# Completion waits in the GpSimd constant-setup block of a two-layer pipelined ViT kernel (patch embedding, causal attention, LoRA-MoE attention)

A Trainium2 kernel in raw Bass, reviewed for correctness before it was run.

## The reference

~~~python
import numpy as np
import jax
import jax.numpy as jnp
def _softmax(x, axis=-1):
    return jax.nn.softmax(x, axis=axis)
def _gelu(x):
    return jax.nn.gelu(x, approximate=True)
def _silu(x):
    return jax.nn.silu(x)
def _sigmoid(x):
    return jax.nn.sigmoid(x)
def _layernorm(x, axis=-1, eps=1e-05):
    m = jnp.mean(x, axis=axis, keepdims=True)
    v = jnp.var(x, axis=axis, keepdims=True)
    return (x - m) / jnp.sqrt(v + eps)
def _scatter_add(tgt, idx, src, axis=0):
    return tgt.at[idx].add(src)
def _segment_sum(src, seg, n):
    return jax.ops.segment_sum(src, seg, n)
kernel_name = 'mk_vit_tower_postln_d1_tok_img768_r4_76e0e3'
def setup_inputs(seed: int=0):
    np.random.seed(seed)
    _w = jnp.asarray
    def _rec_inputs():
        import jax
        import jax.numpy as jnp
        _rk = jax.random.key(seed)
        x = -9.25966e-05 + 0.999892 * jax.random.normal(jax.random.fold_in(_rk, 1), (64, 3, 112, 112), jnp.float32)
        return x
    x = _rec_inputs()
    def _L0_tok_setup():
        import jax, jax.numpy as jnp
        import numpy as np
        PATCH = 16
        EMBED = 192
        key = jax.random.key(seed)
        k1, k2 = jax.random.split(key)
        x = jax.random.normal(k1, (64, 3, 128, 96), dtype=jnp.float32)
        W = jax.random.normal(k2, (EMBED, 3 * PATCH * PATCH), dtype=jnp.float32) * (1.0 / np.sqrt(3 * PATCH * PATCH))
        return {'x': x, 'W': W}
    _L0_tok_all = _L0_tok_setup()
    _L0_tok_in = {k: v for k, v in _L0_tok_all.items() if k in ('W',)}
    del _L0_tok_all
    def _L0_attn_setup():
        import jax, jax.numpy as jnp
        import numpy as np
        N_HEAD = 12
        key = jax.random.key(seed)
        ks = jax.random.split(key, 6)
        B, T, C = (8, 256, 192)
        x = jax.random.normal(ks[0], (B, T, C), dtype=jnp.float32)
        w_attn = jax.random.normal(ks[1], (C, 3 * C), dtype=jnp.float32) * 0.02
        b_attn = jnp.zeros((3 * C,), dtype=jnp.float32)
        w_proj = jax.random.normal(ks[2], (C, C), dtype=jnp.float32) * 0.02
        b_proj = jnp.zeros((C,), dtype=jnp.float32)
        rel_emb = jax.random.normal(ks[3], (2 * 256 - 1, C // N_HEAD), dtype=jnp.float32) * 0.02
        return {'x': x, 'w_attn': w_attn, 'b_attn': b_attn, 'w_proj': w_proj, 'b_proj': b_proj, 'rel_emb': rel_emb}
    _L0_attn_all = _L0_attn_setup()
    _L0_attn_in = {k: v for k, v in _L0_attn_all.items() if k in ('w_attn', 'b_attn', 'w_proj', 'b_proj', 'rel_emb')}
    del _L0_attn_all
    def _L0_ffn_setup():
        import jax, jax.numpy as jnp
        import numpy as np
        DIM = 192
        NUM_HEADS = 12
        HEAD_DIM = DIM // NUM_HEADS
        SCALE = HEAD_DIM ** (-0.5)
        NUM_EXPERTS = 8
        RANK = 16
        ALPHA = 32
        TOPK = 2
        SCALING = ALPHA / RANK
        B, S = (8, 256)
        key = jax.random.key(seed)
        ks = jax.random.split(key, 12)
        d, e, r = (DIM, NUM_EXPERTS, RANK)
        inp = {'x': jax.random.normal(ks[0], (B, S, d), jnp.float32), 'Wg': jax.random.normal(ks[1], (e, d), jnp.float32) * 0.02, 'bg': jax.random.normal(ks[2], (e,), jnp.float32) * 0.02, 'Wqkv': jax.random.normal(ks[3], (3 * d, d), jnp.float32) * 0.02, 'bqkv': jax.random.normal(ks[4], (3 * d,), jnp.float32) * 0.02, 'Wproj': jax.random.normal(ks[5], (d, d), jnp.float32) * 0.02, 'bproj': jax.random.normal(ks[6], (d,), jnp.float32) * 0.02, 'A': jax.random.normal(ks[7], (e, r, d), jnp.float32) * 0.05, 'ba': jax.random.normal(ks[8], (e, r), jnp.float32) * 0.02, 'Bm': jax.random.normal(ks[9], (e, 3 * d, r), jnp.float32) * 0.05, 'bb': jax.random.normal(ks[10], (e, 3 * d), jnp.float32) * 0.02}
        return inp
    _L0_ffn_all = _L0_ffn_setup()
    _L0_ffn_in = {k: v for k, v in _L0_ffn_all.items() if k in ('Wg', 'bg', 'Wqkv', 'bqkv', 'Wproj', 'bproj', 'A', 'ba', 'Bm', 'bb')}
    del _L0_ffn_all
    return {'x': x, 'L0_tok_W': _L0_tok_in['W'], 'L0_attn_w_attn': _L0_attn_in['w_attn'], 'L0_attn_b_attn': _L0_attn_in['b_attn'], 'L0_attn_w_proj': _L0_attn_in['w_proj'], 'L0_attn_b_proj': _L0_attn_in['b_proj'], 'L0_attn_rel_emb': _L0_attn_in['rel_emb'], 'L0_ffn_Wg': _L0_ffn_in['Wg'], 'L0_ffn_bg': _L0_ffn_in['bg'], 'L0_ffn_Wqkv': _L0_ffn_in['Wqkv'], 'L0_ffn_bqkv': _L0_ffn_in['bqkv'], 'L0_ffn_Wproj': _L0_ffn_in['Wproj'], 'L0_ffn_bproj': _L0_ffn_in['bproj'], 'L0_ffn_A': _L0_ffn_in['A'], 'L0_ffn_ba': _L0_ffn_in['ba'], 'L0_ffn_Bm': _L0_ffn_in['Bm'], 'L0_ffn_bb': _L0_ffn_in['bb']}
def reference(x, L0_tok_W, L0_attn_w_attn, L0_attn_b_attn, L0_attn_w_proj, L0_attn_b_proj, L0_attn_rel_emb, L0_ffn_Wg, L0_ffn_bg, L0_ffn_Wqkv, L0_ffn_bqkv, L0_ffn_Wproj, L0_ffn_bproj, L0_ffn_A, L0_ffn_ba, L0_ffn_Bm, L0_ffn_bb):
    import jax
    import jax.numpy as jnp
    def _L0_tok_ref(x, W):
        import jax, jax.numpy as jnp
        import numpy as np
        PATCH = 16
        EMBED = 192
        B, C, H, Wd = x.shape
        p = PATCH
        hp, wp = (H // p, Wd // p)
        patches = x.reshape(B, C, hp, p, wp, p).transpose(0, 1, 2, 4, 3, 5)
        patches = patches.reshape(B, C, hp * wp, p, p).transpose(0, 2, 1, 3, 4)
        patches = patches.reshape(B, hp * wp, C * p * p)
        return jnp.einsum('bnd,ed->bne', patches, W)
    def _L0_attn_ref(x, w_attn, b_attn, w_proj, b_proj, rel_emb):
        import jax, jax.numpy as jnp
        import numpy as np
        N_HEAD = 12
        b, t, c = x.shape
        h = N_HEAD
        d = c // h
        scale = d ** (-0.5)
        qkv = x @ w_attn + b_attn
        q, k, v = jnp.split(qkv, 3, axis=-1)
        split_heads = lambda z: z.reshape(b, t, h, d).transpose(0, 2, 1, 3)
        q, k, v = map(split_heads, (q, k, v))
        q = q * scale
        scores = jnp.einsum('bhid,bhjd->bhij', q, k)
        rel = rel_emb[:t]
        rel = jnp.concatenate([jnp.zeros_like(rel[:1]), rel], axis=0)[:-1]
        scores = scores + jnp.einsum('bhid,jd->bhij', q, rel)
        causal = jnp.tril(jnp.ones((t, t), dtype=bool))
        scores = jnp.where(causal, scores, -jnp.inf)
        probs = jax.nn.softmax(scores, axis=-1)
        y = jnp.einsum('bhij,bhjd->bhid', probs, v)
        y = y.transpose(0, 2, 1, 3).reshape(b, t, c)
        return y @ w_proj + b_proj
    def _L0_ffn_ref(x, Wg, bg, Wqkv, bqkv, Wproj, bproj, A, ba, Bm, bb):
        import jax, jax.numpy as jnp
        import numpy as np
        DIM = 192
        NUM_HEADS = 12
        HEAD_DIM = DIM // NUM_HEADS
        SCALE = HEAD_DIM ** (-0.5)
        NUM_EXPERTS = 8
        RANK = 16
        ALPHA = 32
        TOPK = 2
        SCALING = ALPHA / RANK
        B, S = (8, 256)
        b, s, d = x.shape
        t = b * s
        xf = x.reshape(t, d)
        probs = jax.nn.softmax(xf @ Wg.T + bg, axis=-1)
        top_w, top_idx = jax.lax.top_k(probs, TOPK)
        combine = jnp.zeros((t, NUM_EXPERTS), x.dtype).at[jnp.arange(t)[:, None], top_idx].add(top_w)
        h = jnp.einsum('td,erd->ter', xf, A) + ba
        hw = h * combine[:, :, None]
        delta = jnp.einsum('ter,eor->to', hw, Bm) + combine @ bb
        delta = delta * SCALING
        qkv = xf @ Wqkv.T + bqkv + delta
        qkv = qkv.reshape(b, s, 3, NUM_HEADS, HEAD_DIM)
        qkv = jnp.transpose(qkv, (2, 0, 3, 1, 4))
        q, k, v = (qkv[0], qkv[1], qkv[2])
        attn = jax.nn.softmax(jnp.einsum('bhsd,bhtd->bhst', q, k) * SCALE, axis=-1)
        out = jnp.einsum('bhst,bhtd->bhsd', attn, v)
        out = jnp.transpose(out, (0, 2, 1, 3)).reshape(b, s, d)
        return out @ Wproj.T + bproj
    h = _L0_tok_ref(x, L0_tok_W)
    h = _layernorm(h + _L0_attn_ref(h, L0_attn_w_attn, L0_attn_b_attn, L0_attn_w_proj, L0_attn_b_proj, L0_attn_rel_emb), axis=-1)
    h = _layernorm(h + _L0_ffn_ref(h, L0_ffn_Wg, L0_ffn_bg, L0_ffn_Wqkv, L0_ffn_bqkv, L0_ffn_Wproj, L0_ffn_bproj, L0_ffn_A, L0_ffn_ba, L0_ffn_Bm, L0_ffn_bb), axis=-1)
    return h
_drawn_inputs = setup_inputs
def setup_inputs(seed=0):
    import zlib
    import numpy as np
    out = dict(_drawn_inputs(seed))
    spreads = {'L0_attn_b_attn': (0.0, 0.267), 'L0_attn_b_proj': (0.0, 0.1)}
    factors = {'L0_attn_rel_emb': 8.0,
     'L0_ffn_Wg': 8.0,
     'L0_ffn_bg': 8.0,
     'L0_ffn_Wqkv': 3.971,
     'L0_ffn_bqkv': 8.0,
     'L0_ffn_Wproj': 3.498,
     'L0_ffn_bproj': 21.832,
     'L0_ffn_A': 8.0,
     'L0_ffn_ba': 8.0,
     'L0_ffn_Bm': 8.0,
     'L0_ffn_bb': 8.0}
    for name, (base, spread) in spreads.items():
        noise = np.random.default_rng([zlib.crc32(name.encode()), seed]).standard_normal(out[name].shape)
        drawn = base * np.exp(spread * noise) if base else spread * noise
        out[name] = jnp.asarray(drawn.astype(out[name].dtype))
    for name, factor in factors.items():
        out[name] = (out[name] * factor).astype(out[name].dtype)
    return out
~~~

## The kernel before

This version failed with a data race:

~~~text
RaceCondition: Serialization hazard (Pool instruction with Q7 core 0 writing SBUF partitions 64-79 then Pool instruction with Q7 core 4 writing SBUF partitions 64-79): the earlier instruction is Pool instruction #12 and engine Pool is only synchronized with Pool instructions through #10 when the current instruction issues; two Q7 cores both reading, or both writing, the same 16 SBUF partitions at the same time can corrupt data and hang the Pool engine (seen on trn2 hardware). Make the Pool engine wait for the earlier instruction's completion before it issues the current one.
Earlier instruction:
I-144 :  PL TensorScalarAffineSelect out=[dt.bfloat16@causal_set+18816:[[294, 64], [1, 294]]] in=[R[Pool_val_-246811958_145], dt.bfloat16@causal_set+18816:[[294, 64], [1, 294]]] base=0 pattern=[[0, 6], [-1, 49]] channel_multiplier=1 compare_op=AluOpType.is_ge fill_value=nan 
Current instruction:
I-147 :  PL Memset out=[dt.float32@headmask_set:[[6, 96], [1, 6]]] mode=Const constant=1065353216  update:S[pool_step]++1
~~~

~~~python
from contextlib import ExitStack
from types import SimpleNamespace
import concourse.bass as bass
from concourse import mybir
F32 = mybir.dt.float32
BF16 = mybir.dt.bfloat16
U32 = mybir.dt.uint32
ALU = mybir.AluOpType
ACT = mybir.ActivationFunctionType
AX = mybir.AxisListType
def build(nc, x, tok_w, w_attn, b_attn, w_proj, b_proj, rel_emb, wg, bg, wqkv, bqkv, wproj2, bproj2,
          lora_a, lora_ba, lora_b, lora_bb, out):
    NB, CH, HI, WI = x.shape
    E, PD = tok_w.shape
    PATCH = 16
    HP, WP = HI // PATCH, WI // PATCH
    S = HP * WP
    SEQ = 2
    T = SEQ * S
    TILES = NB // SEQ
    GB = 16
    GROUPS = NB // GB
    GT = GB // SEQ
    GP = HP * GB
    H = 12
    D = E // H
    C = E // 2
    HC = H // 2
    KX = PD // 128
    NE, R, _ = lora_a.shape
    ER = NE * R
    QKV = 3 * E
    PB = 64
    PP = PB + S
    PAIRS = H // 2
    SCALE = float(D) ** -0.5
    LORA_SCALE = 32 / R
    EPS = 1e-5
    NEG = -1e30
    assert PD == KX * 128 and S <= PB and D * 2 == 32 and ER == 128 and 6 * 98 == H * S
    with ExitStack() as ctx:
        def sb(name, shape, dt=F32):
            return ctx.enter_context(nc.sbuf_tensor(name, shape, dt))
        def sem(name):
            return ctx.enter_context(nc.semaphore(name))
        ps = ctx.enter_context(nc.psum_tensor("ps", [128, 8, 512], F32))
        ident = sb("ident", [128, 128])
        ident_bf = sb("ident_bf", [128, 128], BF16)
        causal = sb("causal", [128, HC * S], BF16)
        headmask = sb("headmask", [C, HC])
        iota8i = sb("iota8i", [PP, NE], mybir.dt.int32)
        iota8 = sb("iota8", [PP, NE])
        eps_col = sb("eps_col", [T, 1])
        two_rows = sb("two_rows", [1 + NE, 1])
        tokw_raw = sb("tokw_raw", [C, 2, PD])
        xr = sb("xr", [GP, CH * WP, PATCH * PATCH])
        xr_flat = xr[0:C].rearrange("p a b -> p (a b)")
        wqkv_raw = xr_flat[:, 0:6 * E].rearrange("p (m k) -> p m k", m=6)
        wproj_raw = xr_flat[:, 6 * E:8 * E].rearrange("p (m k) -> p m k", m=2)
        bm_raw = xr_flat[:, 8 * E:8 * E + 6 * ER].rearrange("p (m e r) -> p m e r", m=6, e=NE)
        a_raw = sb("a_raw", [ER, E])
        g_raw = sb("g_raw", [NE, E])
        b6_raw = sb("b6_raw", [6, C])
        rel_raw = sb("rel_raw", [S, HC, D])
        ext_raw = sb("ext_raw", [1 + NE, QKV])
        tokw = sb("tokw", [128, KX, E])
        w1 = sb("w1", [C, 2, QKV])
        p1 = sb("p1", [C + 1, 2, E])
        b6 = sb("b6", [C, 6])
        qbias = sb("qbias", [C, 2])
        relt = sb("relt", [C, S])
        relk = sb("relk", [C, 2, S])
        w2 = sb("w2", [C + 1 + NE, 2, QKV])
        b2 = sb("b2", [ER, QKV])
        p2 = sb("p2", [C + 1, 2, E])
        lora = sb("lora", [C + 1, 2, ER + NE])
        xb = [sb(f"xb{u}", [GP, CH, PATCH * WI]) for u in range(2)]
        xt = sb("xt", [128, KX, GB * S])
        hstage = [sb(f"hstage{u}", [T, E]) for u in range(2)]
        h_all = sb("h_all", [T, TILES * E])
        ht_all = sb("ht_all", [C, TILES * 2 * T])
        def layer(n, bank):
            L = SimpleNamespace(n=n, bq=bank, bm=bank + 1, bs=bank + 2)
            L.ht = sb(f"ht{n}", [C + 1 + NE, 2, 128])
            L.qt = sb(f"qt{n}", [C, 2, T])
            L.kt = sb(f"kt{n}", [C, 2, T])
            L.kbd = sb(f"kbd{n}", [C, 2, SEQ, HC, S])
            L.vbd = sb(f"vbd{n}", [128, SEQ, E])
            L.mx = sb(f"mx{n}", [PP, H])
            L.p = sb(f"probs{n}", [PP, H, 64])
            L.sum = sb(f"sum{n}", [PP, H])
            L.rsum = sb(f"rsum{n}", [PP, H])
            L.pt = sb(f"pt{n}", [PP, PAIRS, PP])
            L.yt = sb(f"yt{n}", [C + 1, 2, T])
            L.res = sb(f"res{n}", [T, E])
            L.st = sb(f"st{n}", [T, 6])
            L.mv = sb(f"mv{n}", [T, 2])
            L.lnv = sb(f"lnv{n}", [T, 1])
            L.rstd = sb(f"rstd{n}", [T, 1])
            for name in ("ht_ready", "qk_done", "v_done", "q_ready", "k_ready", "kbd_ready", "v_ready",
                         "scores_done", "mx_ready", "sub_ready", "exp_ready", "sum_ready", "rsum_ready",
                         "p_ready", "ptr_done", "pt_ready_a", "pt_ready_b", "pv_done", "yt_ready",
                         "proj_done", "res_ready", "st_ready", "mv_ready", "lnv_ready", "rstd_ready", "ln_ready"):
                setattr_(L, name, sem(f"{name}{n}"))
            return L
        def setattr_(ns, name, value):
            ns.__dict__[name] = value
        L1 = layer(1, 0)
        L2 = layer(2, 4)
        h1s = sb("h1s", [T, E])
        o_sb = sb("o_sb", [T, E])
        hwt = sb("hwt", [ER, 128])
        nmax = sb("nmax", [PP, 1])
        ex = sb("ex", [PP, NE])
        esum = sb("esum", [PP, 1])
        resum = sb("resum", [PP, 1])
        top8 = sb("top8", [PP, 8])
        idx8 = sb("idx8", [PP, 8], U32)
        idxf = sb("idxf", [PP, 2])
        en = sb("en", [PP, NE])
        pick0 = sb("pick0", [PP, NE])
        pick1 = sb("pick1", [PP, NE])
        comb = sb("comb", [PP, 1 + NE])
        hw = sb("hw", [PP, ER])
        tokw_loaded = sem("tokw_loaded")
        weights_loaded = sem("weights_loaded")
        x_loaded = [sem(f"x_loaded{u}") for u in range(2)]
        rel_zeroed = sem("rel_zeroed")
        pool_step = sem("pool_step")
        consts_ready = sem("consts_ready")
        dve_consts = sem("dve_consts")
        prep_tr = sem("prep_tr")
        prep_act = sem("prep_act")
        prep_dve = sem("prep_dve")
        prep_extra = sem("prep_extra")
        xr_ready = sem("xr_ready")
        xtr_done = sem("xtr_done")
        xt_act = sem("xt_act")
        xt_dve = sem("xt_dve")
        emb_done = sem("emb_done")
        hstage_ready = sem("hstage_ready")
        htr_done = sem("htr_done")
        htall_ready = sem("htall_ready")
        hall_ready = sem("hall_ready")
        tr2_done = sem("tr2_done")
        lora_done = sem("lora_done")
        nmax_ready = sem("nmax_ready")
        ex_ready = sem("ex_ready")
        router_step = sem("router_step")
        hw_ready = sem("hw_ready")
        hwtr_done = sem("hwtr_done")
        hwt_ready = sem("hwt_ready")
        h1_kept = sem("h1_kept")
        out_stored = sem("out_stored")
        W_DMAS = 27
        prep = []
        for half in range(2):
            for k in range(0, KX, 3):
                prep.append(([(tokw_raw[:, half, (k + j) * 128:(k + j + 1) * 128], j * C) for j in range(3)],
                             128, 3 * C, tokw[:, k:k + 3, half * C:(half + 1) * C], 1.0))
        TOK_PREP = len(prep)
        for kc in range(2):
            for m in range(0, 6, 3):
                prep.append(([(wqkv_raw[:, m + j, kc * C:(kc + 1) * C], j * C) for j in range(3)],
                             C, 3 * C, w2[0:C, kc, m * C:(m + 3) * C], 1.0))
        for m in range(0, 6, 3):
            prep.append(([(bm_raw[:, m + j, :, :].rearrange("p e r -> p (e r)"), j * C) for j in range(3)],
                         ER, 3 * C, b2[:, m * C:(m + 3) * C], LORA_SCALE))
        for kc in range(2):
            prep.append(([(wproj_raw[:, j, kc * C:(kc + 1) * C], j * C) for j in range(2)],
                         C, 2 * C, p2[0:C, kc, :], 1.0))
            prep.append(([(a_raw[:, kc * C:(kc + 1) * C], 0), (g_raw[:, kc * C:(kc + 1) * C], ER)],
                         C, ER + NE, lora[0:C, kc, :], 1.0))
        prep.append(([(b6_raw[:, :], 0)], C, 6, b6[:, :], 1.0))
        prep.append(([(rel_raw[:, :, :].rearrange("p h d -> p (h d)"), 0)], C, S, relt[:, :], 1.0))
        N_PREP = len(prep)
        XE = 2 * WP
        def run(eng, iteration):
            for i in range(3):
                iteration(i, lambda s, i=i: i >= s)
            with eng.Fori(3, TILES) as i:
                iteration(i, lambda s: True)
            for i in range(TILES, TILES + 3):
                iteration(i, lambda s, i=i: i - s < TILES)
        def at(eng, semaphore, n):
            if not (isinstance(n, int) and n <= 0):
                eng.wait_ge(semaphore, n)
        block = ctx.enter_context(nc.Block())
        @block.sync
        def _(sp):
            def load_x(g):
                src = x[g * GB:(g + 1) * GB].rearrange("b c (h q) w -> h b c (q w)", q=PATCH)
                for hp in range(HP):
                    sp.dma_start(xb[g % 2][hp * GB:(hp + 1) * GB], src[hp]).then_inc(x_loaded[g % 2], 16)
            sp.dma_start(tokw_raw[:], tok_w.rearrange("(h p) k -> p h k", p=C)).then_inc(tokw_loaded, 16)
            load_x(0)
            def load_w(dst, src):
                sp.dma_start(dst, src).then_inc(weights_loaded, 16)
            load_w(w1[:], w_attn.rearrange("(k p) n -> p k n", p=C))
            load_w(p1[0:C], w_proj.rearrange("(k p) n -> p k n", p=C))
            load_w(p1[C:C + 1, 0, :], b_proj.unsqueeze(0))
            load_w(b6_raw[:], b_attn.rearrange("(m p) -> m p", p=C))
            sp.wait_ge(rel_zeroed, 1)
            for h in range(HC):
                load_w(rel_raw[1:S, h, :], rel_emb[0:S - 1])
            load_w(wqkv_raw, wqkv.rearrange("(m p) k -> p m k", p=C))
            load_w(ext_raw[0:1], bqkv.unsqueeze(0))
            load_w(ext_raw[1:1 + NE], lora_bb)
            load_w(wproj_raw, wproj2.rearrange("(m p) k -> p m k", p=C))
            load_w(p2[C:C + 1, 0, :], bproj2.unsqueeze(0))
            load_w(a_raw[:], lora_a.rearrange("e r k -> (e r) k"))
            load_w(g_raw[:], wg)
            load_w(lora[C:C + 1, 0, 0:ER], lora_ba.rearrange("e r -> (e r)").unsqueeze(0))
            load_w(lora[C:C + 1, 0, ER:ER + NE], bg.unsqueeze(0))
            for e in range(NE):
                load_w(bm_raw[:, :, e, :], lora_b[e].rearrange("(m p) r -> p m r", p=C))
            load_x(1)
            for g in range(2, GROUPS):
                sp.wait_ge(xr_ready, CH * (g - 1))
                load_x(g)
            out_rows = out.rearrange("b n e -> (b n) e")
            with sp.Fori(0, TILES) as t:
                sp.wait_ge(L2.ln_ready, t + 1)
                sp.dma_start(out_rows[bass.ds(t * T, T)], o_sb[:]).then_inc(out_stored, 16)
            sp.wait_ge(out_stored, 16 * TILES)
        @block.gpsimd
        def _(pool):
            steps = [0]
            def step(ins):
                steps[0] += 1
                ins.then_inc(pool_step, 1)
                pool.wait_ge(pool_step, steps[0])
            nc.gpsimd.memset(rel_raw[:], 0.0).then_inc(rel_zeroed, 1)
            step(nc.gpsimd.memset(ident[:], 0.0))
            step(nc.gpsimd.affine_select(out=ident[:], in_=ident[:], compare_op=ALU.not_equal, fill=1.0,
                                         base=0, pattern=[[-1, 128]], channel_multiplier=1))
            nc.gpsimd.tensor_copy(ident_bf[:], ident[:])
            step(nc.gpsimd.memset(causal[:], 0.0))
            cz = causal[:].rearrange("p (h j) -> p h j", h=HC)
            for p0 in (0, PB):
                nc.gpsimd.affine_select(out=cz[p0:p0 + 64], in_=cz[p0:p0 + 64], compare_op=ALU.is_ge, fill=NEG,
                                        base=0, pattern=[[0, HC], [-1, S]], channel_multiplier=1)
            step(nc.gpsimd.memset(headmask[:], 1.0))
            step(nc.gpsimd.affine_select(out=headmask[:], in_=headmask[:], compare_op=ALU.is_ge, fill=0.0,
                                         base=0, pattern=[[-D, HC]], channel_multiplier=1))
            step(nc.gpsimd.affine_select(out=headmask[:], in_=headmask[:], compare_op=ALU.is_ge, fill=0.0,
                                         base=D - 1, pattern=[[D, HC]], channel_multiplier=-1))
            step(nc.gpsimd.iota(iota8i[:], pattern=[[1, NE]], base=0, channel_multiplier=0))
            nc.gpsimd.tensor_copy(iota8[:], iota8i[:])
            for L in (L1, L2):
                nc.gpsimd.memset(L.ht[:], 0.0)
                nc.gpsimd.memset(L.vbd[:], 0.0)
                nc.gpsimd.memset(L.p[:], 0.0)
                nc.gpsimd.memset(L.yt[C:C + 1], 1.0)
            nc.gpsimd.memset(eps_col[:], EPS)
            step(nc.gpsimd.memset(hwt[:], 0.0))
            nc.gpsimd.memset(L2.ht[C:C + 1 + NE], 1.0)
            nc.gpsimd.memset(comb[:], 1.0).then_inc(consts_ready, 1)
            with pool.Fori(0, GROUPS) as g:
                for k in range(GT):
                    pool.wait_ge(hstage_ready, g * GT + (k + 1))
                    nc.gpsimd.tensor_copy(h_all[:, bass.ds(g * (GT * E) + k * E, E)],
                                          hstage[k % 2][:]).then_inc(hall_ready, 1)
            def take_input(t):
                if not (isinstance(t, int) and t == 0):
                    pool.wait_ge(L1.v_done, t)
                nc.gpsimd.tensor_copy(
                    L1.ht[0:C].rearrange("p c (s q) -> p c s q", s=2)[:, :, :, 0:S],
                    ht_all[:, bass.ds(t * (2 * T), 2 * T)].rearrange("p (c s j) -> p c s j", c=2, s=SEQ),
                ).then_inc(L1.ht_ready, 1)
            def block_diagonal(L, t):
                pool.wait_ge(L.k_ready, t + 1)
                if not (isinstance(t, int) and t == 0):
                    pool.wait_ge(L.scores_done, t)
                for c in range(2):
                    last = nc.gpsimd.tensor_tensor(
                        L.kbd[:, c],
                        L.kt[:, c, :].rearrange("p (s j) -> p s j", s=SEQ)[:, :, None, :].to_broadcast([C, SEQ, HC, S]),
                        headmask[:, None, :, None].to_broadcast([C, SEQ, HC, S]), ALU.mult)
                last.then_inc(L.kbd_ready, 1)
            def iteration(i, live):
                if live(0):
                    take_input(i)
                    block_diagonal(L1, i)
                if live(2):
                    block_diagonal(L2, i - 2)
            pool.wait_ge(htall_ready, TILES)
            run(pool, iteration)
        @block.tensor
        def _(pe):
            pe.wait_ge(consts_ready, 1)
            pe.wait_ge(tokw_loaded, 16)
            for n, (parts, rows, cols, dst, scale) in enumerate(prep):
                if n == TOK_PREP:
                    pe.wait_ge(weights_loaded, 16 * W_DMAS)
                if n >= 8:
                    pe.wait_ge(prep_act if n % 2 == 0 else prep_dve, (n - 8) // 2 + 1)
                for src, col in parts:
                    k = src.shape[0]
                    last = nc.tensor.transpose(ps[0:rows, n % 8, col:col + (cols if len(parts) == 1 else k)],
                                               src, ident[0:k, 0:k])
                last.then_inc(prep_tr, 1)
            pe.wait_ge(prep_act, (N_PREP + 1) // 2)
            pe.wait_ge(prep_dve, N_PREP // 2)
            def htranspose(n, k):
                pe.wait_ge(hstage_ready, n + 1)
                pe.wait_ge(htall_ready, (n - 1) if k >= 1 else n)
                for c in range(2):
                    last = nc.tensor.transpose(ps[0:C, 6 + k % 2, c * T:(c + 1) * T],
                                               hstage[k % 2][:, c * C:(c + 1) * C], ident[0:T, 0:T])
                last.then_inc(htr_done, 1)
            with pe.Fori(0, GROUPS // 2) as gg:
                for u in range(2):
                    pe.wait_ge(xr_ready, gg * (2 * CH) + (u + 1) * CH)
                    for n in range(XE):
                        w, half = n // 2, n % 2
                        if n >= 4:
                            pe.wait_ge(xt_act if n % 2 == 0 else xt_dve,
                                       gg * XE + (u * WP + (n - 4) // 2 + 1))
                        for j in range(3):
                            k = half * 3 + j
                            last = nc.tensor.transpose(
                                ps[:, n % 4, j * GP:(j + 1) * GP],
                                xr[:, (k // 2) * WP + w, (k % 2) * 128:(k % 2) * 128 + 128], ident[0:GP, 0:GP])
                        last.then_inc(xtr_done, 1)
                    pe.wait_ge(xt_act, gg * XE + (u + 1) * WP)
                    pe.wait_ge(xt_dve, gg * XE + (u + 1) * WP)
                    for k in range(GT):
                        n = gg * (2 * GT) + (u * GT + k)
                        pe.wait_ge(hstage_ready, (n - 1) if k >= 1 else n)
                        for kx in range(KX):
                            last = nc.tensor.matmul(ps[0:T, 4 + k % 2, 0:E], xt[:, kx, k * T:(k + 1) * T],
                                                    tokw[:, kx, :], start=(kx == 0), stop=(kx == KX - 1))
                        last.then_inc(emb_done, 1)
                        if k >= 1:
                            htranspose(gg * (2 * GT) + (u * GT + k - 1), k - 1)
                    htranspose(gg * (2 * GT) + (u * GT + GT - 1), GT - 1)
            pe.wait_ge(htall_ready, TILES)
            def scores(L, t):
                at(pe, L.q_ready, t + 1)
                at(pe, L.kbd_ready, t + 1)
                at(pe, L.res_ready, t)
                for c in range(2):
                    if L is L1:
                        nc.tensor.matmul(ps[:, L.bs + c, 0:HC * S], ident_bf[:], causal[:], start=True, stop=False)
                    for s in range(SEQ):
                        last = nc.tensor.matmul(ps[s * PB:s * PB + S, L.bs + c, 0:HC * S],
                                                L.qt[:, c, s * S:(s + 1) * S],
                                                L.kbd[:, c, s].rearrange("p h j -> p (h j)"),
                                                start=(L is L2), stop=True)
                last.then_inc(L.scores_done, 1)
            def project(L, chunks, w_of, t):
                at(pe, L.q_ready, t)
                at(pe, L.k_ready, t)
                for m in range(4):
                    for n, (k, src) in enumerate(chunks):
                        last = nc.tensor.matmul(
                            ps[0:C, L.bq, m * T:(m + 1) * T], w_of(n)[0:k, m * C:(m + 1) * C],
                            src.rearrange("p (s q) -> p s q", s=2)[:, :, 0:S],
                            start=(n == 0), stop=(n == len(chunks) - 1))
                last.then_inc(L.qk_done, 1)
                at(pe, L.v_ready, t)
                for n, (k, src) in enumerate(chunks):
                    last = nc.tensor.matmul(ps[0:PP, L.bm, 0:E], src[:, 0:PP], w_of(n)[0:k, 2 * E:3 * E],
                                            start=(n == 0), stop=(n == len(chunks) - 1))
                last.then_inc(L.v_done, 1)
            def transpose_probs(L, t):
                at(pe, L.p_ready, t + 1)
                pf = L.p[:].rearrange("p h j -> p (h j)")
                for g in range(PAIRS):
                    last = nc.tensor.transpose(ps[0:PP, L.bs + g // 3, (g % 3) * PP:(g % 3 + 1) * PP],
                                               pf[:, g * 128:g * 128 + PP], ident[0:PP, 0:PP])
                last.then_inc(L.ptr_done, 1)
            def weigh_values(L, t):
                at(pe, L.pt_ready_a, t + 1)
                at(pe, L.pt_ready_b, t + 1)
                at(pe, L.v_ready, t + 1)
                for g in range(PAIRS):
                    for s in range(SEQ):
                        last = nc.tensor.matmul(
                            ps[32 * (g % 3):32 * (g % 3) + 32, L.bs, (g // 3) * T + s * S:(g // 3) * T + (s + 1) * S],
                            L.vbd[0:PP, s, 32 * g:32 * g + 32], L.pt[:, g, s * PB:s * PB + S],
                            start=True, stop=True)
                last.then_inc(L.pv_done, 1)
            def out_project(L, w, t):
                at(pe, L.yt_ready, t + 1)
                for c, k in ((0, C + 1), (1, C)):
                    last = nc.tensor.matmul(ps[0:T, L.bs + 1, 0:E], L.yt[0:k, c, :], w[0:k, c, :],
                                            start=(c == 0), stop=(c == 1))
                last.then_inc(L.proj_done, 1)
            def transpose_h1(t):
                at(pe, L1.ln_ready, t + 1)
                at(pe, L2.v_ready, t)
                for c in range(2):
                    last = nc.tensor.transpose(ps[0:C, L2.bm, c * T:(c + 1) * T], h1s[:, c * C:(c + 1) * C],
                                               ident[0:T, 0:T])
                last.then_inc(tr2_done, 1)
            def route(t):
                at(pe, L2.ht_ready, t + 1)
                for c, k in ((0, C + 1), (1, C)):
                    last = nc.tensor.matmul(ps[0:PP, L2.bm, 0:ER + NE], L2.ht[0:k, c, 0:PP],
                                            lora[0:k, c, :], start=(c == 0), stop=(c == 1))
                last.then_inc(lora_done, 1)
            def transpose_hw(t):
                at(pe, hw_ready, t + 1)
                nc.tensor.transpose(ps[0:1 + NE, L2.bm, 128:128 + PP], comb[:], ident[0:PP, 0:PP])
                nc.tensor.transpose(ps[0:ER, L2.bm, 0:PP], hw[:], ident[0:PP, 0:PP]).then_inc(hwtr_done, 1)
            chunks1 = [(C, L1.ht[0:C, 0, :]), (C, L1.ht[0:C, 1, :])]
            chunks2 = [(C + 1 + NE, L2.ht[:, 0, :]), (C, L2.ht[0:C, 1, :]), (ER, hwt[:, :])]
            w_of1 = lambda n: w1[:, n, :]
            w_of2 = lambda n: b2[:, :] if n == 2 else w2[:, n, :]
            for c in range(2):
                last = nc.tensor.matmul(ps[:, L2.bs + c, 0:HC * S], ident_bf[:], causal[:], start=True, stop=True)
            def iteration(i, live):
                a, b, c, d = i, i - 1, i - 2, i - 3
                if live(1):
                    scores(L1, b)
                if live(3):
                    scores(L2, d)
                if live(2):
                    transpose_h1(c)
                if live(0):
                    at(pe, L1.ht_ready, a + 1)
                    project(L1, chunks1, w_of1, a)
                if live(2):
                    route(c)
                if live(1):
                    transpose_probs(L1, b)
                    weigh_values(L1, b)
                if live(2):
                    transpose_hw(c)
                if live(3):
                    transpose_probs(L2, d)
                if live(1):
                    out_project(L1, p1, b)
                if live(2):
                    at(pe, hwt_ready, c + 1)
                    project(L2, chunks2, w_of2, c)
                if live(3):
                    weigh_values(L2, d)
                    out_project(L2, p2, d)
            run(pe, iteration)
        xt_view = xt[:].rearrange("p k (b h w) -> p k h b w", b=GB, h=HP)
        @block.scalar
        def _(act):
            nc.scalar.preload_act_table_set("natural_log_exp_and_others")
            act.wait_ge(consts_ready, 1)
            for n, (parts, rows, cols, dst, scale) in enumerate(prep):
                if n % 2 == 0:
                    act.wait_ge(prep_tr, n + 1)
                    src = ps[0:rows, n % 8, 0:cols]
                    if len(dst.shape) == 3:
                        src = src.rearrange("p (a b) -> p a b", a=dst.shape[1])
                    nc.scalar.activation(dst, src, ACT.Copy, scale=scale).then_inc(prep_act, 1)
            with act.Fori(0, GROUPS) as g:
                act.wait_ge(emb_done, g * GT)
                for w in range(WP):
                    act.wait_ge(xtr_done, g * XE + (2 * w + 1))
                    for j in range(3):
                        last = nc.scalar.copy(
                            xt_view[:, j, :, :, w],
                            ps[:, (2 * w) % 4, j * GP:(j + 1) * GP].rearrange("p (h b) -> p h b", h=HP))
                    last.then_inc(xt_act, 1)
                for k in range(GT):
                    act.wait_ge(emb_done, g * GT + (k + 1))
                    if k >= 1:
                        act.wait_ge(htr_done, g * GT + (k - 1))
                        act.wait_ge(hall_ready, g * GT + (k - 1))
                    else:
                        act.wait_ge(htr_done, g * GT)
                        act.wait_ge(hall_ready, g * GT)
                    nc.scalar.copy(hstage[k % 2][:], ps[0:T, 4 + k % 2, 0:E]).then_inc(hstage_ready, 1)
            def exponent(L, t):
                at(act, L.sub_ready, t + 1)
                nc.scalar.activation(L.p[:, :, 0:S], L.p[:, :, 0:S], ACT.Exp).then_inc(L.exp_ready, 1)
            def take_q(L, t):
                at(act, L.qk_done, t + 1)
                at(act, L.scores_done, t)
                if L is L1:
                    for c in range(2):
                        last = nc.scalar.activation(L.qt[:, c, :], ps[0:C, L.bq, c * T:(c + 1) * T],
                                                    ACT.Identity, scale=SCALE, bias=qbias[:, c:c + 1])
                else:
                    last = nc.scalar.activation(L.qt[:].rearrange("p c t -> p (c t)"), ps[0:C, L.bq, 0:2 * T],
                                                ACT.Copy, scale=SCALE)
                last.then_inc(L.q_ready, 1)
            def take_v(L, t):
                at(act, L.v_done, t + 1)
                at(act, L.pv_done, t)
                src = ps[:, L.bm, 0:E].rearrange("p (g e d) -> p g e d", g=PAIRS, e=2)
                for s in range(SEQ):
                    dst = L.vbd[:, s, :].rearrange("p (g e d) -> p g e d", g=PAIRS, e=2)
                    for e in range(2):
                        last = nc.scalar.copy(dst[e * PB:e * PB + S, :, e, :], src[s * PB:s * PB + S, :, e, :])
                last.then_inc(L.v_ready, 1)
            def take_pt(L, t):
                at(act, L.ptr_done, t + 1)
                nc.scalar.copy(L.pt[:, 0:3, :].rearrange("p g i -> p (g i)"),
                               ps[0:PP, L.bs, 0:3 * PP]).then_inc(L.pt_ready_a, 1)
            def take_y(L, t):
                at(act, L.pv_done, t + 1)
                at(act, L.proj_done, t)
                if L is L1:
                    for c in range(2):
                        last = nc.scalar.activation(L.yt[0:C, c, :], ps[0:C, L.bs, c * T:(c + 1) * T],
                                                    ACT.Identity, bias=b6[:, 4 + c:5 + c])
                else:
                    last = nc.scalar.copy(L.yt[0:C].rearrange("p c t -> p (c t)"), ps[0:C, L.bs, 0:2 * T])
                last.then_inc(L.yt_ready, 1)
            def take_h1(t):
                at(act, tr2_done, t + 1)
                at(act, L2.v_done, t)
                nc.scalar.copy(L2.ht[0:C].rearrange("p c (s q) -> p c s q", s=2)[:, :, :, 0:S],
                               ps[0:C, L2.bm, 0:2 * T].rearrange("p (c s j) -> p c s j", c=2, s=SEQ)
                               ).then_inc(L2.ht_ready, 1)
            def router_exp(t):
                at(act, nmax_ready, t + 1)
                nc.scalar.activation(ex[:], ps[0:PP, L2.bm, ER:ER + NE], ACT.Exp, bias=nmax[:, 0:1],
                                     accum_out=esum[:, 0:1]).then_inc(ex_ready, 1)
            def take_hw(t):
                at(act, hwtr_done, t + 1)
                nc.scalar.copy(L2.ht[C:C + 1 + NE, 0, 0:PP], ps[0:1 + NE, L2.bm, 128:128 + PP])
                nc.scalar.copy(hwt[:, 0:PP], ps[0:ER, L2.bm, 0:PP]).then_inc(hwt_ready, 1)
            def inverse_deviation(L, t):
                at(act, L.mv_ready, t + 1)
                at(act, L.ln_ready, t)
                nc.scalar.activation(L.lnv[:], L.mv[:, 1:2], ACT.Ln, bias=eps_col[:, 0:1]).then_inc(L.lnv_ready, 1)
                at(act, L.lnv_ready, t + 1)
                nc.scalar.activation(L.rstd[:], L.lnv[:], ACT.Exp, scale=-0.5).then_inc(L.rstd_ready, 1)
            act.wait_ge(prep_extra, 1)
            def iteration(i, live):
                a, b, c, d = i, i - 1, i - 2, i - 3
                if live(1):
                    exponent(L1, b)
                if live(2):
                    take_h1(c)
                if live(0):
                    take_q(L1, a)
                if live(2):
                    router_exp(c)
                if live(1):
                    take_pt(L1, b)
                if live(3):
                    exponent(L2, d)
                if live(1):
                    take_y(L1, b)
                if live(2):
                    take_hw(c)
                if live(0):
                    take_v(L1, a)
                if live(3):
                    take_pt(L2, d)
                if live(1):
                    inverse_deviation(L1, b)
                if live(2):
                    take_q(L2, c)
                if live(3):
                    take_y(L2, d)
                if live(2):
                    take_v(L2, c)
                if live(3):
                    inverse_deviation(L2, d)
            run(act, iteration)
        @block.vector
        def _(dve):
            dve.wait_ge(consts_ready, 1)
            for n, (parts, rows, cols, dst, scale) in enumerate(prep):
                if n % 2 == 1:
                    dve.wait_ge(prep_tr, n + 1)
                    src = ps[0:rows, n % 8, 0:cols]
                    if len(dst.shape) == 3:
                        src = src.rearrange("p (a b) -> p a b", a=dst.shape[1])
                    if scale == 1.0:
                        last = nc.vector.tensor_copy(dst, src)
                    else:
                        last = nc.vector.tensor_scalar(dst, src, scale, None, ALU.mult)
                    last.then_inc(prep_dve, 1)
            dve.wait_ge(prep_dve, N_PREP // 2)
            dve.wait_ge(prep_act, (N_PREP + 1) // 2)
            for c in range(2):
                nc.vector.tensor_scalar(relk[:, c, :], relt[:], b6[:, 2 + c:3 + c], None, ALU.add)
            nc.vector.memset(two_rows[:], LORA_SCALE).then_inc(dve_consts, 1)
            dve.wait_ge(dve_consts, 1)
            nc.vector.memset(two_rows[0:1], 1.0).then_inc(dve_consts, 1)
            dve.wait_ge(dve_consts, 2)
            nc.vector.tensor_scalar(w2[C:C + 1 + NE, 0, :], ext_raw[:], two_rows[:, 0:1], None, ALU.mult)
            nc.vector.tensor_scalar(qbias[:], b6[:, 0:2], SCALE, None, ALU.mult).then_inc(prep_extra, 1)
            dve.wait_ge(prep_extra, 1)
            def regroup(u, loaded):
                dve.wait_ge(x_loaded[u], loaded)
                for ch in range(CH):
                    nc.vector.tensor_copy(
                        xr[:, ch * WP:(ch + 1) * WP, :].rearrange("p w (q v) -> p q w v", q=PATCH),
                        xb[u][:, ch, :].rearrange("p (q w v) -> p q w v", q=PATCH, w=WP)).then_inc(xr_ready, 1)
            with dve.Fori(0, GROUPS // 2) as gg:
                for u in range(2):
                    dve.wait_ge(emb_done, gg * (2 * GT) + u * GT)
                    regroup(u, gg * (16 * HP) + 16 * HP)
                    for w in range(WP):
                        dve.wait_ge(xtr_done, gg * (2 * XE) + (u * XE + 2 * w + 2))
                        for j in range(3):
                            last = nc.vector.tensor_copy(
                                xt_view[:, 3 + j, :, :, w],
                                ps[:, (2 * w + 1) % 4, j * GP:(j + 1) * GP].rearrange("p (h b) -> p h b", h=HP))
                        last.then_inc(xt_dve, 1)
                    for k in range(GT):
                        dve.wait_ge(htr_done, gg * (2 * GT) + (u * GT + k + 1))
                        nc.vector.tensor_copy(
                            ht_all[:, bass.ds(gg * (2 * GT * 2 * T) + (u * GT + k) * 2 * T, 2 * T)],
                            ps[0:C, 6 + k % 2, 0:2 * T]).then_inc(htall_ready, 1)
            dve.wait_ge(hall_ready, TILES)
            def score_view(L):
                return ps[0:PP, L.bs:L.bs + 2, 0:HC * S].rearrange("p b (h j) -> p b h j", h=HC)
            def probs_view(L):
                return L.p[:, :, 0:S].rearrange("p (b h) j -> p b h j", b=2)
            def subtract_max(L, t):
                at(dve, L.scores_done, t + 1)
                nc.vector.tensor_reduce(L.mx[:].rearrange("p (b h) -> p b h", b=2), score_view(L), AX.X,
                                        ALU.max).then_inc(L.mx_ready, 1)
                at(dve, L.mx_ready, t + 1)
                at(dve, L.ptr_done, t)
                nc.vector.tensor_tensor(
                    probs_view(L), score_view(L),
                    L.mx[:].rearrange("p (b h) -> p b h", b=2)[:, :, :, None].to_broadcast([PP, 2, HC, S]),
                    ALU.subtract).then_inc(L.sub_ready, 1)
            def normalise(L, t):
                at(dve, L.exp_ready, t + 1)
                nc.vector.tensor_reduce(L.sum[:], L.p[:, :, 0:S], AX.X, ALU.add).then_inc(L.sum_ready, 1)
                at(dve, L.sum_ready, t + 1)
                nc.vector.reciprocal(L.rsum[:], L.sum[:]).then_inc(L.rsum_ready, 1)
                at(dve, L.rsum_ready, t + 1)
                nc.vector.tensor_tensor(L.p[:, :, 0:S], L.p[:, :, 0:S],
                                        L.rsum[:, :, None].to_broadcast([PP, H, S]),
                                        ALU.mult).then_inc(L.p_ready, 1)
            def take_k(L, t):
                at(dve, L.qk_done, t + 1)
                at(dve, L.kbd_ready, t)
                src = ps[0:C, L.bq, 2 * T:4 * T].rearrange("p (c s j) -> p c s j", c=2, s=SEQ)
                if L is L1:
                    last = nc.vector.tensor_tensor(
                        L.kt[:].rearrange("p c (s j) -> p c s j", s=SEQ), src,
                        relk[:, :, None, :].to_broadcast([C, 2, SEQ, S]), ALU.add)
                else:
                    last = nc.vector.tensor_copy(L.kt[:].rearrange("p c (s j) -> p c s j", s=SEQ), src)
                last.then_inc(L.k_ready, 1)
            def take_pt(L, t):
                at(dve, L.ptr_done, t + 1)
                nc.vector.tensor_copy(L.pt[:, 3:6, :].rearrange("p g i -> p (g i)"),
                                      ps[0:PP, L.bs + 1, 0:3 * PP]).then_inc(L.pt_ready_b, 1)
            def layernorm(L, t):
                at(dve, L.proj_done, t + 1)
                if not (isinstance(t, int) and t == 0) and L is L2:
                    at(dve, h1_kept, t + 1)
                nc.vector.tensor_tensor(L.res[:], ps[0:T, L.bs + 1, 0:E], h_all[:, bass.ds(t * E, E)],
                                        ALU.add).then_inc(L.res_ready, 1)
                at(dve, L.res_ready, t + 1)
                nc.vector.bn_stats(L.st[:], L.res[:]).then_inc(L.st_ready, 1)
                at(dve, L.st_ready, t + 1)
                nc.vector.memset(L.mv[0:1, :], 0.0)
                nc.vector.bn_aggr(L.mv[:], L.st[:]).then_inc(L.mv_ready, 1)
                at(dve, L.rstd_ready, t + 1)
                if L is L1:
                    at(dve, tr2_done, t)
                    nc.vector.tensor_scalar(h1s[:], L.res[:], L.mv[:, 0:1], L.rstd[:, 0:1], ALU.subtract,
                                            ALU.mult).then_inc(L.ln_ready, 1)
                    nc.vector.tensor_scalar(h_all[:, bass.ds(t * E, E)], L.res[:], L.mv[:, 0:1], L.rstd[:, 0:1],
                                            ALU.subtract, ALU.mult).then_inc(h1_kept, 1)
                else:
                    at(dve, out_stored, t * 16)
                    nc.vector.tensor_scalar(o_sb[:], L.res[:], L.mv[:, 0:1], L.rstd[:, 0:1], ALU.subtract,
                                            ALU.mult).then_inc(L.ln_ready, 1)
            def router_max(t):
                at(dve, lora_done, t + 1)
                nc.vector.tensor_reduce(nmax[:], ps[0:PP, L2.bm, ER:ER + NE], AX.X, ALU.max,
                                        negate=True).then_inc(nmax_ready, 1)
            RS = 5
            def combine(t):
                def step(ins, k):
                    ins.then_inc(router_step, 1)
                    at(dve, router_step, t * RS + k)
                at(dve, ex_ready, t + 1)
                nc.vector.reciprocal(resum[:], esum[:])
                step(nc.vector.max(top8[:], ex[:]), 1)
                nc.vector.tensor_scalar(en[:], ex[:], resum[:, 0:1], None, ALU.mult)
                step(nc.vector.max_index(idx8[:], top8[:], ex[:]), 2)
                step(nc.vector.tensor_copy(idxf[:], idx8[:, 0:2]), 3)
                nc.vector.scalar_tensor_tensor(out=pick0[:], in0=iota8[:], scalar=idxf[:, 0:1], in1=en[:],
                                               op0=ALU.is_equal, op1=ALU.mult)
                step(nc.vector.scalar_tensor_tensor(out=pick1[:], in0=iota8[:], scalar=idxf[:, 1:2], in1=en[:],
                                                    op0=ALU.is_equal, op1=ALU.mult), 4)
                step(nc.vector.tensor_tensor(comb[:, 1:1 + NE], pick0[:], pick1[:], ALU.add), 5)
                nc.vector.tensor_tensor(
                    hw[:].rearrange("p (e r) -> p e r", e=NE),
                    ps[0:PP, L2.bm, 0:ER].rearrange("p (e r) -> p e r", e=NE),
                    comb[:, 1:1 + NE][:, :, None].to_broadcast([PP, NE, R]), ALU.mult).then_inc(hw_ready, 1)
            def iteration(i, live):
                a, b, c, d = i, i - 1, i - 2, i - 3
                if live(1):
                    subtract_max(L1, b)
                    normalise(L1, b)
                if live(0):
                    take_k(L1, a)
                if live(3):
                    subtract_max(L2, d)
                if live(2):
                    router_max(c)
                if live(1):
                    take_pt(L1, b)
                if live(2):
                    combine(c)
                if live(3):
                    normalise(L2, d)
                if live(1):
                    layernorm(L1, b)
                if live(3):
                    take_pt(L2, d)
                if live(2):
                    take_k(L2, c)
                if live(3):
                    layernorm(L2, d)
            run(dve, iteration)
_INS = ['x', 'L0_tok_W', 'L0_attn_w_attn', 'L0_attn_b_attn', 'L0_attn_w_proj', 'L0_attn_b_proj', 'L0_attn_rel_emb',
        'L0_ffn_Wg', 'L0_ffn_bg', 'L0_ffn_Wqkv', 'L0_ffn_bqkv', 'L0_ffn_Wproj', 'L0_ffn_bproj', 'L0_ffn_A',
        'L0_ffn_ba', 'L0_ffn_Bm', 'L0_ffn_bb']
_OUT = ((64, 49, 192), 'float32')
def kernel(**inputs):
    import numpy as _np
    import concourse.bacc as _bacc
    from concourse import mybir as _mybir
    from concourse.bass_utils import run_bass_kernel_spmd as _run
    nc = _bacc.Bacc("TRN2", target_bir_lowering=False, num_devices=1)
    arrays, args = {}, []
    for name in _INS:
        a = _np.ascontiguousarray(inputs[name])
        arrays[f"in_{name}"] = a
        args.append(nc.dram_tensor(f"in_{name}", a.shape, _mybir.dt.from_np(a.dtype), kind="ExternalInput").ap())
    args.append(nc.dram_tensor("out_0", _OUT[0], _mybir.dt.from_np(_np.dtype(_OUT[1])), kind="ExternalOutput").ap())
    build(nc, *args)
    r = _run(nc, [arrays], core_ids=[0])
    return r.results[0]["out_0"]
~~~

## The change

The GpSimd preamble builds the identity, causal and head masks, the iota row and the zero or one padding of the per-layer buffers. Some of these instructions start at partition 64 or 96, so different Q7 cores could touch the same 16 partitions in consecutive instructions. The change routes nearly every setup instruction through `step`, which increments `pool_step` and makes the Pool queue wait for it before the next issue. The compute pipeline on the other engines is left as it was.

~~~diff
--- before.py
+++ after.py
@@ -233,29 +233,29 @@
             nc.gpsimd.memset(rel_raw[:], 0.0).then_inc(rel_zeroed, 1)
             step(nc.gpsimd.memset(ident[:], 0.0))
             step(nc.gpsimd.affine_select(out=ident[:], in_=ident[:], compare_op=ALU.not_equal, fill=1.0,
                                          base=0, pattern=[[-1, 128]], channel_multiplier=1))
-            nc.gpsimd.tensor_copy(ident_bf[:], ident[:])
+            step(nc.gpsimd.tensor_copy(ident_bf[:], ident[:]))
             step(nc.gpsimd.memset(causal[:], 0.0))
             cz = causal[:].rearrange("p (h j) -> p h j", h=HC)
             for p0 in (0, PB):
-                nc.gpsimd.affine_select(out=cz[p0:p0 + 64], in_=cz[p0:p0 + 64], compare_op=ALU.is_ge, fill=NEG,
-                                        base=0, pattern=[[0, HC], [-1, S]], channel_multiplier=1)
+                step(nc.gpsimd.affine_select(out=cz[p0:p0 + 64], in_=cz[p0:p0 + 64], compare_op=ALU.is_ge, fill=NEG,
+                                             base=0, pattern=[[0, HC], [-1, S]], channel_multiplier=1))
             step(nc.gpsimd.memset(headmask[:], 1.0))
             step(nc.gpsimd.affine_select(out=headmask[:], in_=headmask[:], compare_op=ALU.is_ge, fill=0.0,
                                          base=0, pattern=[[-D, HC]], channel_multiplier=1))
             step(nc.gpsimd.affine_select(out=headmask[:], in_=headmask[:], compare_op=ALU.is_ge, fill=0.0,
                                          base=D - 1, pattern=[[D, HC]], channel_multiplier=-1))
             step(nc.gpsimd.iota(iota8i[:], pattern=[[1, NE]], base=0, channel_multiplier=0))
-            nc.gpsimd.tensor_copy(iota8[:], iota8i[:])
+            step(nc.gpsimd.tensor_copy(iota8[:], iota8i[:]))
             for L in (L1, L2):
-                nc.gpsimd.memset(L.ht[:], 0.0)
-                nc.gpsimd.memset(L.vbd[:], 0.0)
-                nc.gpsimd.memset(L.p[:], 0.0)
-                nc.gpsimd.memset(L.yt[C:C + 1], 1.0)
-            nc.gpsimd.memset(eps_col[:], EPS)
+                step(nc.gpsimd.memset(L.ht[:], 0.0))
+                step(nc.gpsimd.memset(L.vbd[:], 0.0))
+                step(nc.gpsimd.memset(L.p[:], 0.0))
+                step(nc.gpsimd.memset(L.yt[C:C + 1], 1.0))
+            step(nc.gpsimd.memset(eps_col[:], EPS))
             step(nc.gpsimd.memset(hwt[:], 0.0))
-            nc.gpsimd.memset(L2.ht[C:C + 1 + NE], 1.0)
+            step(nc.gpsimd.memset(L2.ht[C:C + 1 + NE], 1.0))
             nc.gpsimd.memset(comb[:], 1.0).then_inc(consts_ready, 1)
             with pool.Fori(0, GROUPS) as g:
                 for k in range(GT):
                     pool.wait_ge(hstage_ready, g * GT + (k + 1))
~~~

## The check

The check is the build for the chip, then a run in the instruction-level simulator with its race detector on. The run must end, and the outputs must be finite and agree with the reference within bounds. The ways it can end:

A. it passes
B. a data race: two accesses to the same memory (SBUF, PSUM or DRAM) that nothing orders, a PSUM bank conflict among them
C. a semaphore race: a wait that different increments can meet, or an increment or clear that is not ordered with a wait and can change what the wait sees
D. deadlock or hang: instructions wait on each other for ever, whether the build finds the cycle, the simulator stops, or the run times out
E. NaN or inf turns up in an output or on the way
F. wrong values: finite, but they differ from the reference by more than the check allows
G. a read of memory that was never written or still holds another tile's data, or an access out of bounds
H. the build refuses the kernel: no space, an operand or instruction that the hardware rules do not allow, or a check of the builder such as low-precision accumulation
I. the chip stops the program with an error

## The review, before the run

**Pool preamble.** `step` now wraps 22 instructions, and each waits for its own count, so `pool_step` has one writer and one order. The reported pair, `cz[64:128]` then `headmask`, is separated. The other off-zero starts, `L.yt[C:C+1]` and `L2.ht[C:C+1+NE]` at partition 96, are followed by a wait. The two setup instructions without `step`, `rel_raw` and `comb`, start at partition 0, as does every later Pool instruction. `consts_ready` comes from the last memset, after all the waits. This part is closed.

**Loads.** `load_w` runs 4+6+1+2+1+1+2+2+8 = 27 times, which matches `W_DMAS`, and only the full total is waited for. `x_loaded[u]` grows by 112 per group. The next load into that buffer waits for `xr_ready` at 3(g-1), so no partial count can satisfy a wait. `out_stored` has one DMA in flight at a time.

**Prep and embedding.** Prep bank n%8 is reused after the matching `prep_act` or `prep_dve` count. In the embedding phase ScalarE reads banks 0/2 and VectorE reads 1/3. Banks 4–7 are guarded by `hstage_ready` and `htall_ready` at n-1. `hstage` reuse waits for both `htr_done` and `hall_ready`. These are safe.

**Main loop, order.** Walking PE, ScalarE, VectorE and Pool for tiles a, b, c, d finds no cycle. `router_step` gets 5 increments per tile against `t * RS + k`. Rewrites of `qt`, `kt`, `kbd`, `vbd`, `pt`, `yt`, `h1s` and `o_sb` each wait for the earlier reader, directly or through a chain.

**Uninitialised data.** Padding columns 49–63 of `L.p` and `L.ht` are zeroed. Rows 49–63 of the layer-2 score banks are seeded by the mask matmul before the loop and stay finite. `L2.ht` row 96 is 1 and is rewritten with 1.

**Numerics.** The -1e30 mask is finite in bf16. The layer-1 value bias is added after softmax, and the LoRA scale is in both `b2` and `two_rows`. SBUF use is about 203,000 bytes per partition, which fits.

**Least trusted: the q/k evacuation.** `project` puts q and k in one bank: `ps[0:C, L.bq, m * T:(m + 1) * T]`, columns 0–391 of bank 0 (layer 1) or bank 4 (layer 2).
- ScalarE `take_q` reads columns 0–195 after `qk_done >= t+1` and `scores_done >= t`.
- VectorE `take_k` reads columns 196–391 after `qk_done >= t+1` and `kbd_ready >= t`.

Both are released by the same PE increment. Neither waits for `q_ready` or `k_ready` of the current tile, and both cover partitions 0–95. At i = 0 the other waits vanish, so nothing orders the two reads. The Trainium skill, "PSUM — Partial Sum Buffer", says that two different engines on one bank and quadrant collide even when both only read, and even at disjoint columns. Every other ScalarE/VectorE pair here is on separate banks (`take_pt` uses bs and bs+1) or is chained (`nmax_ready`, `ex_ready`, `hw_ready` on bank 5). A detector that refuses two Q7 cores both reading the same partitions may well refuse this too.

**Second doubt.** `nc.vector.memset(L.mv[0:1, :], 0.0)` is followed at once by `bn_aggr(L.mv[:], ...)`, with no wait between two VectorE writes of the same bytes. Elsewhere the code does wait in this situation: `two_rows` uses `dve_consts`. In-order writes would give the right value, but a strict check could call it a write-after-write race. It comes later in the run than the q/k pair.

The change touches neither place, and the earlier run stopped before reaching them.

Chances: A 0.36, B 0.53, C 0.02, D 0.02, E 0.01, F 0.03, G 0.01, H 0.01, I 0.01.

Forecast: B.

## The result

The version failed with a data race.

~~~text
PsumBankConflict: PSUM bank conflict (core 0): Activation READ(ps) and the earlier DVE READ(ps) both use PSUM bank 0, partitions 0-31, and nothing orders them: the earlier instruction is DVE instruction #143 and engine Activation is only synchronized with DVE instructions through #142. Two engines may not access one 2048-byte PSUM bank within the same 32-partition quadrant at the same time, reads included and whether or not their bytes overlap (here partitions 0-95 on DVE and 0-95 on Activation): the bank is one single-ported RAM per partition and the hardware does not arbitrate. On trn2 the NEFF runs to completion and NRT reports TRAINIUM_NC_ERROR_TYPE_PSUM_COLLISION (NRT_EXEC_COMPLETED_WITH_ERR, code 1004), a colliding read can return corrupted data and a colliding Activation or DVE write is mostly dropped; measured for every pairing of a PE write, an Activation read or write and a DVE read or write in one block, clean across quadrants and across banks. Order the two with a semaphore wait, or put them on different banks. (neuron-cc's scheduler fences such pairs, in a pass concourse does not run; Tile serializes the accesses to each PSUM bank.)
Prior Instruction I-1829 : DVE TensorTensor wait:S[qk_done1]>=1 out=[dt.float32@kt1_set:[[196, 96], [1, 196]]] in=[dt.float32@ps_set+196:[[4096, 96], [1, 196]], dt.float32@relk_set:[[98, 96], [49, 2], [0, 2], [1, 49]]] op=AluOpType.add  update:S[k_ready1]++1
Current Instruction I-1313 : ACT Activation wait:S[qk_done1]>=1 out=[dt.float32@qt1_set:[[196, 96], [1, 98]]] in=[dt.float32@ps_set:[[4096, 96], [1, 98]], dt.float32@qbias_set:[[2, 96], [1, 1]], 0.25, 0] func=ActivationFunctionType.Identity 
~~~

## The repair

A later version passed the same check. Against the failing version:

~~~diff
--- before.py
+++ after.py
@@ -94,6 +94,7 @@
             L.yt = sb(f"yt{n}", [C + 1, 2, T])
             L.res = sb(f"res{n}", [T, E])
             L.st = sb(f"st{n}", [T, 6])
+            L.pad = sb(f"pad{n}", [1, 1])
             L.mv = sb(f"mv{n}", [T, 2])
             L.lnv = sb(f"lnv{n}", [T, 1])
             L.rstd = sb(f"rstd{n}", [T, 1])
@@ -633,7 +634,7 @@
                                         L.rsum[:, :, None].to_broadcast([PP, H, S]),
                                         ALU.mult).then_inc(L.p_ready, 1)
             def take_k(L, t):
-                at(dve, L.qk_done, t + 1)
+                at(dve, L.q_ready, t + 1)
                 at(dve, L.kbd_ready, t)
                 src = ps[0:C, L.bq, 2 * T:4 * T].rearrange("p (c s j) -> p c s j", c=2, s=SEQ)
                 if L is L1:
@@ -656,7 +657,7 @@
                 at(dve, L.res_ready, t + 1)
                 nc.vector.bn_stats(L.st[:], L.res[:]).then_inc(L.st_ready, 1)
                 at(dve, L.st_ready, t + 1)
-                nc.vector.memset(L.mv[0:1, :], 0.0)
+                nc.vector.memset(L.pad[:], 0.0)
                 nc.vector.bn_aggr(L.mv[:], L.st[:]).then_inc(L.mv_ready, 1)
                 at(dve, L.rstd_ready, t + 1)
                 if L is L1:
~~~

## Which parts matter

Each of these was run through the same check:

- only the part of the repair at lines 97 to 97 (from `L.mv = sb(f"mv{n}", [T, 2])`) of the failing version: failed with a data race, as before
- only the part of the repair at lines 636 to 636 (from `at(dve, L.qk_done, t + 1)`) of the failing version: failed with a data race ("RaceCondition: Single-core race (core 0) / WRITE(mv1) without proper synchronization with prior op WRITE(mv1) which is DVE instruction #153, but this WRITE is only synchronized with DVE instructions through #152. / Prior Instruction I-1850 : DVE Memset wait:S[st_ready1]>=1 out=[dt.float32@mv1_set:[[2, 1], [1, 2]]] mode=Const constant=0 ")
- the repair without its part at lines 636 to 636 (from `at(dve, L.qk_done, t + 1)`) of the failing version: failed with a data race, as before
- the repair without its part at lines 659 to 659 (from `nc.vector.memset(L.mv[0:1, :], 0.0)`) of the failing version: failed with a data race ("RaceCondition: Single-core race (core 0) / WRITE(mv1) without proper synchronization with prior op WRITE(mv1) which is DVE instruction #153, but this WRITE is only synchronized with DVE instructions through #152. / Prior Instruction I-1850 : DVE Memset wait:S[st_ready1]>=1 out=[dt.float32@mv1_set:[[2, 1], [1, 2]]] mode=Const constant=0 ")

## Why

**The fault.** `project` writes q and k into one bank with `ps[0:C, L.bq, m * T:(m + 1) * T]`. With T = 98, q takes columns 0–195 and k takes columns 196–391. For layer 1 the bank is 0, and both halves lie on partitions 0–95.

One increment, `last.then_inc(L.qk_done, 1)`, releases two readers on different engines:
- ScalarE in `take_q`, through `at(act, L.qk_done, t + 1)` and `at(act, L.scores_done, t)`.
- VectorE in `take_k`, through `at(dve, L.qk_done, t + 1)` and `at(dve, L.kbd_ready, t)`.

Neither waits for the other's read of the same tile.

**How the message arises.** Both printed instructions carry `wait:S[qk_done1]>=1`. That is t + 1 with t = 0, the first call `iteration(0, ...)`, where `at` drops the two waits on `t`. The VectorE read is the TensorTensor from `ps_set+196` that updates `k_ready1`. The ScalarE read is the first of `take_q`'s two activations, from column 0. ScalarE is synchronized with VectorE only through #142 and this read is #143, so the checker reports bank 0, partitions 0–31. The bytes are disjoint, but the rule goes by bank and quadrant.

By the code the hole is not confined to tile 0. For later t, `scores_done >= t` and `kbd_ready >= t` speak of the previous tile. Layer 2 uses the same two functions on bank 4. The run stopped before showing either.

**What removes it.** In `take_k` the wait becomes `at(dve, L.q_ready, t + 1)`. `q_ready` is incremented by the last activation of `take_q`, so the VectorE read starts after the ScalarE read. `take_q` has itself waited for `qk_done >= t + 1`, so dropping that wait from `take_k` loses nothing. `take_q` does not wait on `k_ready` of the same tile, and the repaired version ran to its end, so the new wait closes no cycle. This is a true ordering, at the price of evacuating k after q. It covers both layers and every tile.

**A second fault behind the first.** With only the `take_k` line repaired, the check fails on `WRITE(mv1)`: `nc.vector.memset(L.mv[0:1, :], 0.0)` is followed by `nc.vector.bn_aggr(L.mv[:], L.st[:])` with no wait between them. Both write row 0 of `mv`. VectorE is synchronized with itself only through #152 and the memset is #153. The repair sends the memset to `L.pad`, so `bn_aggr` is the only writer of `mv`. The overlap is gone, not hidden.

The part runs show that both edits are needed. Without the `take_k` line the bank conflict returns. Without the memset line the `mv1` race appears. The `L.pad` declaration alone changes nothing; it only provides the new target.

**What has nothing to do with it.** The `step` edits in the Pool preamble touch neither place. The earlier Pool hazard did not come back, and the run then reached a fault that was already in the old text.

**Not settled.** Nothing shown says what the memset is for. Nothing reads `L.pad`, so deleting the memset would probably pass too (not run). Putting q and k in different banks would also separate these two readers (not run), but the two layers already use all eight banks in the main loop, so any bank chosen has other users to order against. Whether the `mv` overlap ever gives a wrong value was not shown.

## On a chip

Yes for the bank conflict, whenever the two reads overlap in time: the Trainium skill, "PSUM — Partial Sum Buffer", reports that a ScalarE read against a VectorE read in one bank and quadrant, disjoint columns included, raises the collision error with status 1004 and mostly returns wrong data to the colliding readers. Whether these two reads overlap on a given tile is not measured. For the `mv` overlap nothing shown establishes harm on the chip.

## The review in hindsight

The review was right in letter and in place. The deciding step was to list, for each PSUM bank, the waits of both readers and to see that `take_q` and `take_k` are "released by the same PE increment" and that neither waits for `q_ready` or `k_ready` of the current tile. It then applied the rule by bank and quadrant instead of stopping at disjoint columns.

The second doubt, memset and `bn_aggr` on `L.mv`, was also a real refusal by the checker. It came after the q/k pair, as the review expected.

One addition: "At i = 0 the other waits vanish, so nothing orders the two reads" is right for the first trip, and the later waits do not help either, because `scores_done >= t` and `kbd_ready >= t` concern the previous tile, so by the code the pair is unordered on every trip.

## What to carry to other kernels

When one matmul group fills a bank and one semaphore releases two engines to empty it, look for a wait between those two engines; disjoint columns and read-only access do not make it safe on one bank and quadrant. Chain the second reader on the first reader's completion, or give each its own bank, and check that the next matmul into a bank still waits for every reader of it. The race detector here also refused two consecutive VectorE writes of the same bytes with no wait between them, so look for such pairs too. When a change cures a reported race, search the untouched code for the next one, since the earlier run stopped at its first error.
